# A change to a kernel

A Trainium2 kernel in Tile for eight cores. Each change is traced through the code before it is run; then its result is given, and at the end why.

## The reference

~~~python
import numpy as np
import jax
import jax.numpy as jnp
def _softmax(x, axis=-1):
    return jax.nn.softmax(x, axis=axis)
def _gelu(x):
    return jax.nn.gelu(x, approximate=True)
def _silu(x):
    return jax.nn.silu(x)
def _sigmoid(x):
    return jax.nn.sigmoid(x)
def _layernorm(x, axis=-1, eps=1e-05):
    m = jnp.mean(x, axis=axis, keepdims=True)
    v = jnp.var(x, axis=axis, keepdims=True)
    return (x - m) / jnp.sqrt(v + eps)
def _scatter_add(tgt, idx, src, axis=0):
    return tgt.at[idx].add(src)
def _segment_sum(src, seg, n):
    return jax.ops.segment_sum(src, seg, n)
kernel_name = 'mk_xattn_ffn_d1_seqx_r2_e051df'
def setup_float32(seed: int=0):
    np.random.seed(seed)
    _w = jnp.asarray
    def _rec_inputs():
        import jax
        import jax.numpy as jnp
        _rk = jax.random.key(0)
        x = -0.0002928 + 1 * jax.random.normal(jax.random.fold_in(_rk, 1), (8, 512, 512), jnp.float32)
        _lenS = 512 - jax.random.randint(jax.random.fold_in(_rk, 7), (8,), 0, max(1, 512 // 4) + 1, jnp.int32)
        _lenS2 = 512 - jax.random.randint(jax.random.fold_in(_rk, 8), (8,), 0, max(1, 512 // 4) + 1, jnp.int32)
        _ctx_1024P = jax.random.normal(jax.random.fold_in(_rk, 11), (8, 16, 512), jnp.float32)
        _ctx_1024c = jax.random.dirichlet(jax.random.fold_in(_rk, 511), 0.3 * jnp.ones((16,), jnp.float32), (8, 512))
        _ctx_1024t = jnp.einsum('bsk,bkd->bsd', _ctx_1024c, _ctx_1024P)
        _ctx_1024t = _ctx_1024t * jax.lax.rsqrt(jnp.mean(jnp.square(_ctx_1024t)) + 1e-12) * 0.953939
        ctx_1024 = -1.39393e-06 + 0.999914 * (_ctx_1024t + 0.3 * jax.random.normal(jax.random.fold_in(_rk, 611), (8, 512, 512), jnp.float32))
        return (x, ctx_1024)
    x, ctx_1024 = _rec_inputs()
    def _L0_xattn_setup():
        import jax, jax.numpy as jnp
        import numpy as np
        D_MODEL = 512
        NUM_HEADS = 16
        HEAD_DIM = D_MODEL // NUM_HEADS
        def _split_heads(x):
            B, S, D = x.shape
            return x.reshape(B, S, NUM_HEADS, HEAD_DIM).transpose(0, 2, 1, 3)
        key = jax.random.key(0)
        ks = jax.random.split(key, 11)
        B, S, D = (2, 1024, D_MODEL)
        scale = 1.0 / np.sqrt(D)
        inp = {'q': jax.random.normal(ks[0], (B, S, D), dtype=jnp.float32), 'k': jax.random.normal(ks[1], (B, S, D), dtype=jnp.float32), 'v': jax.random.normal(ks[2], (B, S, D), dtype=jnp.float32), 'Wq': jax.random.normal(ks[3], (D, D), dtype=jnp.float32) * scale, 'bq': jnp.zeros((D,), dtype=jnp.float32), 'Wk': jax.random.normal(ks[4], (D, D), dtype=jnp.float32) * scale, 'bk': jnp.zeros((D,), dtype=jnp.float32), 'Wv': jax.random.normal(ks[5], (D, D), dtype=jnp.float32) * scale, 'bv': jnp.zeros((D,), dtype=jnp.float32), 'Wo': jax.random.normal(ks[6], (D, D), dtype=jnp.float32) * scale, 'bo': jnp.zeros((D,), dtype=jnp.float32)}
        return inp
    _L0_xattn_all = _L0_xattn_setup()
    _L0_xattn_in = {k: v for k, v in _L0_xattn_all.items() if k in ('Wq', 'bq', 'Wk', 'bk', 'Wv', 'bv', 'Wo', 'bo')}
    del _L0_xattn_all
    def _L0_ffn_setup():
        import jax, jax.numpy as jnp
        import numpy as np
        D_MODEL, D_FF, RANK = (512, 2048, 128)
        B, S = (4, 2048)
        key = jax.random.key(0)
        ks = jax.random.split(key, 7)
        return {'x': jax.random.normal(ks[0], (B, S, D_MODEL), dtype=jnp.float32), 'U1': jax.random.normal(ks[1], (D_MODEL, RANK), dtype=jnp.float32) * 0.02, 'V1': jax.random.normal(ks[2], (RANK, D_FF), dtype=jnp.float32) * 0.02, 'b1': jnp.zeros((D_FF,), dtype=jnp.float32), 'U2': jax.random.normal(ks[3], (D_FF, RANK), dtype=jnp.float32) * 0.02, 'V2': jax.random.normal(ks[4], (RANK, D_MODEL), dtype=jnp.float32) * 0.02, 'b2': jnp.zeros((D_MODEL,), dtype=jnp.float32)}
    _L0_ffn_all = _L0_ffn_setup()
    _L0_ffn_in = {k: v for k, v in _L0_ffn_all.items() if k in ('U1', 'V1', 'b1', 'U2', 'V2', 'b2')}
    del _L0_ffn_all
    return {'x': x, 'ctx_1024': ctx_1024, 'L0_xattn_Wq': _L0_xattn_in['Wq'], 'L0_xattn_bq': _L0_xattn_in['bq'], 'L0_xattn_Wk': _L0_xattn_in['Wk'], 'L0_xattn_bk': _L0_xattn_in['bk'], 'L0_xattn_Wv': _L0_xattn_in['Wv'], 'L0_xattn_bv': _L0_xattn_in['bv'], 'L0_xattn_Wo': _L0_xattn_in['Wo'], 'L0_xattn_bo': _L0_xattn_in['bo'], 'L0_ffn_U1': _L0_ffn_in['U1'], 'L0_ffn_V1': _L0_ffn_in['V1'], 'L0_ffn_b1': _L0_ffn_in['b1'], 'L0_ffn_U2': _L0_ffn_in['U2'], 'L0_ffn_V2': _L0_ffn_in['V2'], 'L0_ffn_b2': _L0_ffn_in['b2']}
def reference_float32(x, ctx_1024, L0_xattn_Wq, L0_xattn_bq, L0_xattn_Wk, L0_xattn_bk, L0_xattn_Wv, L0_xattn_bv, L0_xattn_Wo, L0_xattn_bo, L0_ffn_U1, L0_ffn_V1, L0_ffn_b1, L0_ffn_U2, L0_ffn_V2, L0_ffn_b2):
    import jax
    import jax.numpy as jnp
    def _L0_xattn_ref(q, k, v, Wq, bq, Wk, bk, Wv, bv, Wo, bo):
        import jax, jax.numpy as jnp
        import numpy as np
        D_MODEL = 512
        NUM_HEADS = 16
        HEAD_DIM = D_MODEL // NUM_HEADS
        def _split_heads(x):
            B, S, D = x.shape
            return x.reshape(B, S, NUM_HEADS, HEAD_DIM).transpose(0, 2, 1, 3)
        B, S, D = q.shape
        qh = _split_heads(q @ Wq.T + bq)
        kh = _split_heads(k @ Wk.T + bk)
        vh = _split_heads(v @ Wv.T + bv)
        scores = jnp.einsum('bhqd,bhkd->bhqk', qh, kh) / jnp.sqrt(jnp.asarray(HEAD_DIM, dtype=qh.dtype))
        causal = jnp.tril(jnp.ones((S, S), dtype=bool))
        scores = jnp.where(causal[None, None], scores, -jnp.inf)
        attn = jax.nn.softmax(scores, axis=-1)
        out = jnp.einsum('bhqk,bhkd->bhqd', attn, vh)
        out = out.transpose(0, 2, 1, 3).reshape(B, S, D)
        return out @ Wo.T + bo
    def _L0_ffn_ref(x, U1, V1, b1, U2, V2, b2):
        import jax, jax.numpy as jnp
        import numpy as np
        D_MODEL, D_FF, RANK = (512, 2048, 128)
        B, S = (4, 2048)
        P = jnp.einsum('bsd,dr->bsr', x, U1)
        H = jax.nn.gelu(jnp.einsum('bsr,rf->bsf', P, V1) + b1)
        Q = jnp.einsum('bsf,fr->bsr', H, U2)
        return jnp.einsum('bsr,rd->bsd', Q, V2) + b2
    x = x + _L0_xattn_ref(_layernorm(x, axis=-1), ctx_1024, ctx_1024, L0_xattn_Wq, L0_xattn_bq, L0_xattn_Wk, L0_xattn_bk, L0_xattn_Wv, L0_xattn_bv, L0_xattn_Wo, L0_xattn_bo)
    x = x + _L0_ffn_ref(_layernorm(x, axis=-1), L0_ffn_U1, L0_ffn_V1, L0_ffn_b1, L0_ffn_U2, L0_ffn_V2, L0_ffn_b2)
    return x
_drawn_inputs = setup_float32
def setup_float32(seed=0):
    import zlib
    import numpy as np
    out = dict(_drawn_inputs(seed))
    spreads = {'L0_xattn_bq': (0.0, 0.402),
     'L0_xattn_bk': (0.0, 2.0),
     'L0_xattn_bv': (0.0, 0.1),
     'L0_xattn_bo': (0.0, 0.1),
     'L0_ffn_b1': (0.0, 0.8),
     'L0_ffn_b2': (0.0, 0.8)}
    factors = {'L0_ffn_U1': 6.204, 'L0_ffn_V1': 6.204, 'L0_ffn_U2': 4.451, 'L0_ffn_V2': 4.654}
    for name, (base, spread) in spreads.items():
        noise = np.random.default_rng([zlib.crc32(name.encode()), seed]).standard_normal(out[name].shape)
        drawn = base * np.exp(spread * noise) if base else spread * noise
        out[name] = jnp.asarray(drawn.astype(out[name].dtype))
    for name, factor in factors.items():
        out[name] = (out[name] * factor).astype(out[name].dtype)
    return out
def setup_inputs():
    return {k: jnp.asarray(v).astype(jnp.bfloat16) for k, v in setup_float32(0).items()}
def reference(**inputs):
    out = reference_float32(**{k: v.astype(jnp.float32) for k, v in inputs.items()})
    return jax.tree.map(lambda v: v.astype(jnp.bfloat16), out)
~~~

## The kernel

This version passes the check below.

~~~python
import math
import concourse.bass as bass
import concourse.tile as tile
from concourse import mybir
from concourse.libnrt import PhysicalAddress, logical_to_physical_core_id
from concourse.masks import make_identity
from concourse.replica_groups import get_dma_mask_from_physical
BF = mybir.dt.bfloat16
F32 = mybir.dt.float32
ALU = mybir.AluOpType
ACTF = mybir.ActivationFunctionType
POOL = mybir.EngineType.Pool
SP = mybir.EngineType.SP
ENGINES = {
    mybir.EngineType.PE, mybir.EngineType.Activation, mybir.EngineType.DVE, mybir.EngineType.Pool, mybir.EngineType.SP,
}
EPS = 1e-5
MOST = 1e30
def input_shard_spec():
    return {
        "x": (("core_a", "core_b", "hbm"), None, None),
        "ctx_1024": (("core_a", "core_b", "hbm"), None, None),
    }
def _phys(arm, rank):
    return logical_to_physical_core_id(arm.logical - arm.logical % 8 + rank, arm.node_id_4)
def kernel(tc, ins, outs):
    nc = tc.nc
    x, ctx = ins["x"], ins["ctx_1024"]
    Wq, bq = ins["L0_xattn_Wq"], ins["L0_xattn_bq"]
    Wk, bk = ins["L0_xattn_Wk"], ins["L0_xattn_bk"]
    Wv, bv = ins["L0_xattn_Wv"], ins["L0_xattn_bv"]
    Wo, bo = ins["L0_xattn_Wo"], ins["L0_xattn_bo"]
    U1, V1, b1 = ins["L0_ffn_U1"], ins["L0_ffn_V1"], ins["L0_ffn_b1"]
    U2, V2, b2 = ins["L0_ffn_U2"], ins["L0_ffn_V2"], ins["L0_ffn_b2"]
    out = outs[0]
    scale = 1.0 / math.sqrt(32.0)
    with (
        tc.sbuf_pool(name="const", bufs=1) as cp,
        tc.sbuf_pool(name="work", bufs=3) as wp,
        tc.sbuf_pool(name="pt", bufs=4) as ptp,
        tc.psum_pool(name="ps", bufs=3) as psm,
    ):
        ctxT = cp.tile([128, 4, 512], BF, name="ctxT")
        wkT = cp.tile([128, 4, 512], BF, name="wkT")
        wqT = cp.tile([128, 4, 512], BF, name="wqT")
        wvT = cp.tile([128, 4, 512], BF, name="wvT")
        woT = cp.tile([128, 4, 512], BF, name="woT")
        xs = cp.tile([128, 4, 512], BF, name="xs")
        brow = cp.tile([24, 128], BF, name="brow")
        b1p = cp.tile([128, 128], BF, name="b1p")
        ind = cp.tile([128, 4, 4, 128], BF, name="ind")
        bvb = cp.tile([128, 512], BF, name="bvb")
        bob = cp.tile([128, 512], BF, name="bob")
        b2b = cp.tile([128, 512], BF, name="b2b")
        u1 = cp.tile([128, 4, 128], BF, name="u1")
        v1 = cp.tile([128, 2048], BF, name="v1")
        u2 = cp.tile([128, 16, 128], BF, name="u2")
        v2 = cp.tile([128, 512], BF, name="v2")
        ident = cp.tile([128, 128], BF, name="ident")
        mhalf = cp.tile([128, 4], F32, name="mhalf")
        zero = cp.tile([128, 512], BF, name="zero")
        junk = cp.tile([128, 8], F32, name="junk")
        vext = cp.tile([128, 4, 16, 33], BF, name="vext")
        bcol = cp.tile([128, 24], F32, name="bcol")
        xn = cp.tile([128, 4, 512], BF, name="xn")
        xnT = cp.tile([128, 4, 512], BF, name="xnT")
        mv = cp.tile([128, 4, 2], F32, name="mv")
        rstd = cp.tile([128, 4], F32, name="rstd")
        st = cp.tile([128, 4, 6], F32, name="st")
        KT = cp.tile([128, 4, 512], BF, name="KT")
        QT = cp.tile([128, 4, 512], BF, name="QT")
        xb = cp.tile([128, 4, 512], F32, name="xb")
        attnT = cp.tile([128, 4, 512], BF, name="attnT")
        res = cp.tile([128, 4, 512], BF, name="res")
        rl = cp.tile([128, 2, 4, 8, 1], F32, name="rl")
        x1 = cp.tile([128, 4, 512], F32, name="x1")
        x1b = cp.tile([128, 4, 512], F32, name="x1b")
        xn2 = cp.tile([128, 4, 512], BF, name="xn2")
        xn2T = cp.tile([128, 4, 4, 128], BF, name="xn2T")
        mv2 = cp.tile([128, 4, 2], F32, name="mv2")
        st2 = cp.tile([128, 4, 6], F32, name="st2")
        rs2 = cp.tile([128, 4], F32, name="rs2")
        P1 = cp.tile([128, 512], BF, name="P1")
        HT = cp.tile([128, 16, 512], BF, name="HT")
        Q2 = cp.tile([128, 512], BF, name="Q2")
        okm = cp.tile([128, 64], F32, name="okm")
        okn = cp.tile([128, 1], F32, name="okn")
        okb = cp.tile([128, 1], BF, name="okb")
        ones = cp.tile([128, 1], BF, name="ones")
        flag = cp.tile([1, 16], F32, name="flag")
        flags = cp.tile([1, 8, 16], F32, name="flags")
        fsum = cp.tile([1, 1], F32, name="fsum")
        fint = cp.tile([1, 1], mybir.dt.int32, name="fint")
        recv = [cp.tile([128, 7, 512], BF, name=f"recv{i}") for i in range(4)]
        def bcast(v):
            return v.rearrange("(o d) -> o d", o=1).broadcast_to([128, 512])
        def transposed(dst, src, lo, hi):
            nc.sync.dma_start_transpose(out=dst[:, :, lo:hi], in_=src[lo:hi, :])
        sched = tc.manual_schedule(engines=ENGINES)
        sched.__enter__()
        nc.vector.memset(b1p[:], 0.0)
        xr = x[0].rearrange("(a p) d -> p a d", p=128)
        nc.sync.dma_start(out=xs[:, 0:2], in_=xr[:, 0:2])
        nc.scalar.dma_start(out=brow[0:4, :], in_=bq.rearrange("(a b) -> a b", b=128))
        nc.scalar.dma_start(out=brow[4:8, :], in_=bk.rearrange("(a b) -> a b", b=128))
        nc.scalar.dma_start(out=brow[8:24, :], in_=b1.rearrange("(a b) -> a b", b=128))
        nc.scalar.dma_start(out=b1p[0:16, :], in_=b1.rearrange("(a b) -> a b", b=128))
        transposed(ctxT, ctx[0], 0, 256)
        transposed(wkT, Wk, 0, 256)
        transposed(wqT, Wq, 0, 256)
        nc.scalar.dma_start(out=bvb[:], in_=bcast(bv))
        nc.sync.dma_start(out=xs[:, 2:4], in_=xr[:, 2:4])
        transposed(wkT, Wk, 256, 512)
        transposed(wqT, Wq, 256, 512)
        transposed(wvT, Wv, 0, 512)
        transposed(ctxT, ctx[0], 256, 512)
        transposed(woT, Wo, 0, 512)
        nc.sync.dma_start(out=bob[:], in_=bcast(bo))
        nc.sync.dma_start(out=u1[:], in_=U1.rearrange("(a p) r -> p a r", p=128))
        nc.sync.dma_start(out=v1[:], in_=V1[:, :])
        nc.sync.dma_start(out=u2[:], in_=U2.rearrange("(a p) r -> p a r", p=128))
        nc.sync.dma_start(out=v2[:], in_=V2[:, :])
        nc.sync.dma_start(out=b2b[:], in_=bcast(b2))
        nc.vector.memset(zero[:], 0.0)
        nc.vector.memset(junk[:], 0.0)
        nc.scalar.activation(out=junk[:], in_=junk[:], func=ACTF.Exp, scale=1.0)
        make_identity(nc, ident[:])
        nc.gpsimd.memset(mhalf[:], -0.5)
        nc.gpsimd.memset(ones[:], 1.0)
        nc.gpsimd.memset(vext[:, :, :, 32:33], 1.0)
        nc.gpsimd.memset(ind[:], 0.0)
        nc.gpsimd.affine_select(
            out=ind[:], in_=ind[:], pattern=[[-4, 4], [-1, 4], [0, 128]], base=0, channel_multiplier=1,
            compare_op=ALU.not_equal, fill=1.0,
        )
        for _ in range(12):
            w = psm.tile([128, 512], F32, name="warm", tag="m")
            nc.tensor.matmul(w[:], lhsT=zero[:, 0:128], rhs=zero[:], start=True, stop=True)
        def ln1(h):
            a2 = slice(2 * h, 2 * h + 2)
            for a in (2 * h, 2 * h + 1):
                nc.vector.bn_stats(out=st[:, a, :], in_=xs[:, a, :])
            for a in (2 * h, 2 * h + 1):
                nc.vector.bn_aggr(out=mv[:, a, :], in_=st[:, a, :])
            nc.vector.tensor_scalar(out=rstd[:, a2], in0=mv[:, a2, 1], scalar1=EPS, scalar2=None, op0=ALU.add)
            nc.gpsimd.tensor_tensor(out=rstd[:, a2], in0=rstd[:, a2], in1=mhalf[:, 0:2], op=ALU.pow)
        def ln1_apply(h):
            for a in (2 * h, 2 * h + 1):
                nc.vector.tensor_scalar(
                    out=xn[:, a, :], in0=xs[:, a, :], scalar1=mv[:, a, 0:1], scalar2=rstd[:, a : a + 1],
                    op0=ALU.subtract, op1=ALU.mult,
                )
        def x_transpose(a):
            pt = psm.tile([128, 4, 128], BF, name="ptx", tag="m")
            for d in range(4):
                nc.tensor.transpose(pt[:, d, :], xn[:, a, d * 128 : (d + 1) * 128], ident[:])
            nc.vector.tensor_copy(out=xnT[:, :, a * 128 : (a + 1) * 128], in_=pt[:])
        def proj(g, h, wT, src, dst, bofs, eng):
            p = psm.tile([128, 256], F32, name="pp", tag="m")
            cols = slice(h * 256, h * 256 + 256)
            for d in range(4):
                nc.tensor.matmul(
                    p[:], lhsT=wT[:, d, g * 128 : (g + 1) * 128], rhs=src[:, d, cols], start=(d == 0), stop=(d == 3)
                )
            bias = bcol[:, bofs + g : bofs + g + 1]
            if eng == "act":
                nc.scalar.activation(out=dst[:, g, cols], in_=p[:], func=ACTF.Identity, bias=bias, scale=1.0)
            else:
                nc.vector.tensor_scalar(out=dst[:, g, cols], in0=p[:], scalar1=bias, scalar2=None, op0=ALU.add)
        def K(g, h, eng="dve"):
            proj(g, h, wkT, ctxT, KT, 4, eng)
        def Q(g, h, eng="dve"):
            proj(g, h, wqT, xnT, QT, 0, eng)
        def V(kb):
            p = psm.tile([128, 16, 32], F32, name="pv", tag="m")
            for d in range(4):
                nc.tensor.matmul(
                    p[:], lhsT=ctxT[:, d, kb * 128 : (kb + 1) * 128], rhs=wvT[:, d, :], start=(d == 0), stop=(d == 3)
                )
            nc.vector.tensor_tensor(
                out=vext[:, kb, :, 0:32], in0=p[:], in1=bvb[:].rearrange("p (h e) -> p h e", e=32), op=ALU.add
            )
        po = [None] * 4
        pool = {"m": psm}
        def O(i, ds):
            q = slice(i * 128, (i + 1) * 128)
            if ds[0] == 0:
                po[i] = pool["o3" if i == 3 else "m"].tile(
                    [128, 512], F32, name="po", tag="q" if i == 3 else "m"
                )
            for d in ds:
                nc.tensor.matmul(po[i][:], lhsT=attnT[:, d, q], rhs=woT[:, d, :], start=(d == 0), stop=(d == 3))
        def res1(i):
            nc.vector.tensor_tensor(out=x1[:, i, :], in0=po[i][:], in1=xb[:, i, :], op=ALU.add)
        def ln2(i):
            nc.vector.bn_stats(out=st2[:, i, :], in_=x1[:, i, :])
            nc.vector.bn_aggr(out=mv2[:, i, :], in_=st2[:, i, :])
            r = rs2[:, i : i + 1]
            nc.vector.tensor_scalar(out=r, in0=mv2[:, i, 1:2], scalar1=EPS, scalar2=None, op0=ALU.add)
            nc.gpsimd.tensor_tensor(out=r, in0=r, in1=mhalf[:, 0:1], op=ALU.pow)
        def norm(i):
            nc.vector.tensor_scalar(
                out=xn2[:, i, :], in0=x1[:, i, :], scalar1=mv2[:, i, 0:1], scalar2=rs2[:, i : i + 1],
                op0=ALU.subtract, op1=ALU.mult,
            )
        def add_b2(i):
            nc.gpsimd.tensor_tensor(out=x1b[:, i, :], in0=x1[:, i, :], in1=b2b[:], op=ALU.add)
        def add_bo(a):
            nc.gpsimd.tensor_tensor(out=xb[:, a, :], in0=xs[:, a, :], in1=bob[:], op=ALU.add)
        def up_t(i):
            tp = psm.tile([128, 4, 128], BF, name="tpx", tag="m")
            for d in range(4):
                nc.tensor.transpose(tp[:, d, :], xn2[:, i, d * 128 : (d + 1) * 128], ident[:])
            nc.vector.tensor_copy(out=xn2T[:, i], in_=tp[:])
        def up(i):
            pu = psm.tile([128, 128], F32, name="pu", tag="m")
            for d in range(4):
                nc.tensor.matmul(pu[:], lhsT=u1[:, d, :], rhs=xn2T[:, i, d, :], start=(d == 0), stop=(d == 3))
            nc.vector.tensor_copy(out=P1[:, i * 128 : (i + 1) * 128], in_=pu[:])
        def hidden(i, cs, fold=True):
            c = slice(i * 128, (i + 1) * 128)
            for f4 in cs:
                ph = pool["h"].tile([128, 4, 128], F32, name="ph", tag="h")
                if fold:
                    nc.tensor.matmul(ph[:], lhsT=b1p[:], rhs=ind[:, f4], start=True, stop=False)
                for f in range(4):
                    ft = f4 * 4 + f
                    nc.tensor.matmul(
                        ph[:, f, :], lhsT=v1[:, ft * 128 : (ft + 1) * 128], rhs=P1[:, c],
                        start=not fold, stop=(f == 3 or not fold),
                    )
                if fold:
                    nc.scalar.activation(
                        out=HT[:, f4 * 4 : f4 * 4 + 4, c], in_=ph[:], func=ACTF.Gelu_apprx_tanh, scale=1.0
                    )
                else:
                    for f in range(4):
                        ft = f4 * 4 + f
                        nc.scalar.activation(
                            out=HT[:, ft, c], in_=ph[:, f, :], func=ACTF.Gelu_apprx_tanh,
                            bias=bcol[:, 8 + ft : 9 + ft], scale=1.0,
                        )
        def down(i):
            c = slice(i * 128, (i + 1) * 128)
            pq = psm.tile([128, 128], F32, name="pq", tag="m")
            for ft in range(16):
                nc.tensor.matmul(pq[:], lhsT=u2[:, ft, :], rhs=HT[:, ft, c], start=(ft == 0), stop=(ft == 15))
            nc.vector.tensor_copy(out=Q2[:, c], in_=pq[:])
        def fin(i):
            py = psm.tile([128, 512], F32, name="py", tag="m")
            nc.tensor.matmul(py[:], lhsT=Q2[:, i * 128 : (i + 1) * 128], rhs=v2[:], start=True, stop=True)
            nc.vector.tensor_tensor(out=res[:, i, :], in0=py[:], in1=x1b[:, i, :], op=ALU.add)
        def health():
            r = rl[:].rearrange("p a g c e -> p (a g c e)")
            nc.vector.tensor_scalar(out=okm[:], in0=r, scalar1=1.0 / MOST, scalar2=None, op0=ALU.is_ge)
            nc.vector.scalar_tensor_tensor(
                out=okm[:], in0=r, scalar=MOST, in1=okm[:], op0=ALU.is_le, op1=ALU.mult
            )
            nc.vector.reduce_sum(out=okn[:], in_=okm[:], axis=mybir.AxisListType.X)
            nc.vector.tensor_copy(out=okb[:], in_=okn[:])
            p = psm.tile([1, 1], F32, name="pk", tag="m")
            nc.tensor.matmul(p[:], lhsT=okb[:], rhs=ones[:], start=True, stop=True)
            nc.vector.tensor_scalar(
                out=flag[:], in0=p[:].broadcast_to([1, 16]), scalar1=-1.0, scalar2=8192.0, op0=ALU.mult, op1=ALU.add
            )
        PTT = {}
        layout = {
            (0, 0): [(0, 0, 0), (1, 128, 256)],
            (1, 0): [(2, 256, 0), (3, 384, 256)],
            (1, 1): [(0, 256, 0), (1, 256, 256)],
        }
        with (
            tc.psum_pool(name="pscore", bufs=1) as pss,
            tc.psum_pool(name="po", bufs=1) as pso,
        ):
            def S(g, h, r=0):
                if r == 0:
                    PTT[g, h] = ptp.tile([128, 4, 896 if h else 384], BF, name=f"pt{h}", tag=f"pt{h}")
                base, width = (384, 512) if r else (0, 384)
                s = pss.tile([128, 4, 512], F32, name="s", tag="s")
                hi = 256 * (h + 1)
                for kb, q0, o in layout[h, r]:
                    for j in range(4):
                        nc.tensor.matmul(
                            s[:, j, o : o + hi - q0],
                            lhsT=KT[32 * j : 32 * j + 32, g, kb * 128 : (kb + 1) * 128],
                            rhs=QT[32 * j : 32 * j + 32, g, q0:hi],
                            start=True, stop=True,
                        )
                P = PTT[g, h]
                nc.scalar.activation(
                    out=P[:, :, base : base + width], in_=s[:, :, 0:width], func=ACTF.Exp, scale=scale
                )
                if r == 0:
                    for o in (0, 256):
                        diag = P[:, :, o : o + 128]
                        nc.gpsimd.affine_select(
                            out=diag, in_=diag, pattern=[[0, 4], [1, 128]], base=0, channel_multiplier=-1,
                            compare_op=ALU.is_ge, fill=0.0,
                        )
            def AV(g, h):
                ob = pso.tile([128, 264], F32, name="ob", tag="ob")
                P = PTT[g, h]
                for b in range(2):
                    at = [(0, b * 128)] if h == 0 else [(2, b * 128)]
                    if b == 1:
                        at.append((2 * h + 1, 256))
                    if h == 1:
                        at += [(0, 384 + b * 128), (1, 640 + b * 128)]
                    for j in range(4):
                        c = (b * 4 + j) * 33
                        for n, (kb, q) in enumerate(at):
                            nc.tensor.matmul(
                                ob[:, c : c + 33], lhsT=P[:, j, q : q + 128], rhs=vext[:, kb, 4 * g + j, :],
                                start=(n == 0), stop=(n == len(at) - 1),
                            )
                a = wp.tile([128, 8, 32], BF, name="at")
                o3 = ob[:].rearrange("p (h e) -> p h e", e=33)
                r = rl[:, h, g]
                nc.vector.reciprocal(out=r, in_=o3[:, :, 32:33])
                nc.vector.tensor_tensor(out=a[:], in0=o3[:, :, 0:32], in1=r.broadcast_to([128, 8, 32]), op=ALU.mult)
                return a
            def T(g, h, a):
                tp = psm.tile([128, 2, 128], BF, name="tpa", tag="m")
                af = a[:].rearrange("p (b h) e -> p b (h e)", b=2)
                for b in range(2):
                    nc.tensor.transpose(tp[:, b, :], af[:, b, :], ident[:])
                nc.vector.tensor_copy(
                    out=attnT[:, g, h * 256 : h * 256 + 256].rearrange("p (b q) -> p b q", b=2), in_=tp[:]
                )
            ln1(0)
            ln1_apply(0)
            x_transpose(0)
            x_transpose(1)
            pt0 = psm.tile([128, 24], BF, name="pt0", tag="m")
            nc.tensor.transpose(pt0[:], brow[:], ident[0:24, 0:24])
            nc.vector.tensor_copy(out=bcol[:], in_=pt0[:])
            K(0, 0, "act")
            K(1, 0, "act")
            Q(0, 0)
            ln1(1)
            S(0, 0)
            Q(1, 0)
            K(2, 0)
            ln1_apply(1)
            S(1, 0)
            Q(2, 0)
            K(3, 0)
            x_transpose(2)
            x_transpose(3)
            S(2, 0)
            Q(3, 0)
            V(0)
            S(3, 0)
            K(0, 1)
            Q(0, 1)
            V(1)
            S(0, 1, 0)
            K(1, 1)
            Q(1, 1)
            a0 = AV(0, 0)
            S(0, 1, 1)
            a1 = AV(1, 0)
            V(2)
            T(0, 0, a0)
            add_bo(0)
            S(1, 1, 0)
            a2 = AV(2, 0)
            T(1, 0, a1)
            V(3)
            S(1, 1, 1)
            a3 = AV(3, 0)
            K(2, 1)
            Q(2, 1)
            T(2, 0, a2)
            add_bo(1)
            S(2, 1, 0)
            T(3, 0, a3)
            K(3, 1)
            Q(3, 1)
            a0 = AV(0, 1)
            S(2, 1, 1)
            O(0, range(4))
            res1(0)
            ln2(0)
            T(0, 1, a0)
            add_bo(2)
            S(3, 1, 0)
            a1 = AV(1, 1)
            O(1, range(4))
            norm(0)
            res1(1)
            add_bo(3)
            S(3, 1, 1)
            T(1, 1, a1)
            up_t(0)
            a2 = AV(2, 1)
            ln2(1)
            up(0)
            T(2, 1, a2)
            norm(1)
            O(2, range(3))
            up_t(1)
            a3 = AV(3, 1)
            up(1)
        with (
            tc.psum_pool(name="ph", bufs=4, reuse_waits="tile") as phh,
            tc.psum_pool(name="pq", bufs=1, reuse_waits="tile") as pqp,
        ):
            pool["h"], pool["o3"] = phh, pqp
            add_b2(0)
            add_b2(1)
            hidden(0, [0, 1], False)
            T(3, 1, a3)
            O(3, range(3))
            O(2, [3])
            O(3, [3])
            res1(2)
            ln2(2)
            res1(3)
            norm(2)
            ln2(3)
            hidden(0, [2, 3], False)
            hidden(1, [0, 1, 2], False)
            down(0)
            health()
            up_t(2)
            norm(3)
            fin(0)
            hidden(1, [3], False)
            up(2)
            up_t(3)
            hidden(2, [0])
            up(3)
            hidden(2, [1])
            add_b2(2)
            add_b2(3)
            hidden(2, [2])
            down(1)
            hidden(2, [3])
            fin(1)
            hidden(3, [0, 1])
            down(2)
            hidden(3, [2])
            fin(2)
            hidden(3, [3])
            down(3)
            fin(3)
        def gather(cc):
            for arm in tc.SwitchCoreId([POOL, SP], n=256):
                me = arm.logical % 8
                root = PhysicalAddress.from_phys(_phys(arm, 0), arm.node_id_4)
                if me == 0:
                    cc.wait_entry_barrier(synchronizes=[r[:] for r in recv])
                    inc = sum(
                        bin(get_dma_mask_from_physical(_phys(arm, r), arm.pa.phys)).count("1") for r in range(1, 8)
                    )
                    for i in range(4):
                        rows = slice(i * 128, (i + 1) * 128)
                        nc.sync.dma_start(out=out[0, rows, :], in_=res[:, i, :])
                        cc.wait_inc(cc.sems[i], inc, acquire=[recv[i][:]])
                        nc.sync.dma_start(out=out[1:8, rows, :].rearrange("r p d -> p r d"), in_=recv[i][:])
                else:
                    for i in range(4):
                        cc.remote_dma(
                            recv[i][:, me - 1, :], res[:, i, :], remote_sem=cc.sems[i],
                            pid=root.pnc, routing_id=root.rid,
                            dma_engine_mask=get_dma_mask_from_physical(arm.pa.phys, root.phys),
                        )
        groups = [list(range(8))]
        with tc.collective(replica_groups=groups, shared_outs=[flags[:]] + [r[:] for r in recv], sems=5) as cc:
            cc.remote_dma_broadcast_einops(flags[:], flag[:], remote_sem=cc.sems[4], repeat="R p f -> S p R f")
            cc.wait_inc(cc.sems[4], 16, acquire=[flags[:]])
            gather(cc)
        nc.vector.reduce_sum(out=fsum[:], in_=flags[:, :, 0], axis=mybir.AxisListType.X)
        nc.vector.tensor_scalar(out=fint[:], in0=fsum[:], scalar1=0.5, scalar2=None, op0=ALU.is_ge)
        bad = nc.values_load(fint[0:1, 0:1], min_val=0, max_val=1)
        with tc.If(bad != 0, preferred_fallthrough_block=False):
            with (
                tc.psum_pool(name="fs", bufs=1) as fs,
                tc.psum_pool(name="fo", bufs=1) as fo,
            ):
                for b in range(4):
                    nk = (b + 1) * 128
                    qs = slice(b * 128, nk)
                    row = wp.tile([128, 16, 32], BF, name="row")
                    for g in range(4):
                        sc = fs.tile([128, 4, 512], F32, name="sc", tag="s")
                        for j in range(4):
                            nc.tensor.matmul(
                                sc[:, j, 0:nk], lhsT=QT[32 * j : 32 * j + 32, g, qs],
                                rhs=KT[32 * j : 32 * j + 32, g, 0:nk], start=True, stop=True,
                            )
                        sm = x1b
                        nc.vector.tensor_copy(out=sm[:, :, 0:nk], in_=sc[:, :, 0:nk])
                        nc.gpsimd.affine_select(
                            out=sm[:, :, qs], in_=sm[:, :, qs], pattern=[[0, 4], [-1, 128]], base=0,
                            channel_multiplier=1, compare_op=ALU.is_ge, fill=-3e38,
                        )
                        mx = wp.tile([128, 4], F32, name="mx")
                        nc.vector.reduce_max(out=mx[:], in_=sm[:, :, 0:nk], axis=mybir.AxisListType.X)
                        nc.vector.tensor_tensor(
                            out=sm[:, :, 0:nk], in0=sm[:, :, 0:nk],
                            in1=mx[:].rearrange("p (h o) -> p h o", o=1).broadcast_to([128, 4, nk]),
                            op=ALU.subtract,
                        )
                        pr = xn2
                        nc.scalar.activation(out=pr[:, :, 0:nk], in_=sm[:, :, 0:nk], func=ACTF.Exp, scale=scale)
                        ob = fo.tile([128, 4, 33], F32, name="fob", tag="o")
                        for j in range(4):
                            tp = psm.tile([128, 4, 128], BF, name="ftp", tag="m")
                            for kb in range(b + 1):
                                nc.tensor.transpose(tp[:, kb, :], pr[:, j, kb * 128 : (kb + 1) * 128], ident[:])
                            pT = wp.tile([128, 4, 128], BF, name="pT")
                            nc.vector.tensor_copy(out=pT[:, 0 : b + 1], in_=tp[:, 0 : b + 1])
                            for kb in range(b + 1):
                                nc.tensor.matmul(
                                    ob[:, j, :], lhsT=pT[:, kb, :], rhs=vext[:, kb, 4 * g + j, :],
                                    start=(kb == 0), stop=(kb == b),
                                )
                        r = wp.tile([128, 4, 1], F32, name="fr")
                        nc.vector.reciprocal(out=r[:], in_=ob[:, :, 32:33])
                        nc.vector.tensor_tensor(
                            out=row[:, 4 * g : 4 * g + 4, :], in0=ob[:, :, 0:32], in1=r[:].broadcast_to([128, 4, 32]),
                            op=ALU.mult,
                        )
                    tp = psm.tile([128, 4, 128], BF, name="ftr", tag="m")
                    rf = row[:].rearrange("p (g h) e -> p g (h e)", g=4)
                    for g in range(4):
                        nc.tensor.transpose(tp[:, g, :], rf[:, g, :], ident[:])
                    nc.vector.tensor_copy(out=attnT[:, :, qs], in_=tp[:])
            with (
                tc.psum_pool(name="fh", bufs=4) as fh,
                tc.psum_pool(name="fq", bufs=1) as fq,
            ):
                pool["h"], pool["o3"] = fh, fq
                for i in range(4):
                    O(i, range(4))
                    res1(i)
                    ln2(i)
                    add_b2(i)
                    norm(i)
                    up_t(i)
                    up(i)
                    hidden(i, range(4))
                    down(i)
                    fin(i)
            with tc.collective(replica_groups=groups, shared_outs=[r[:] for r in recv], sems=4) as cc:
                gather(cc)
        sched.__exit__(None, None, None)
~~~

## The check

Each version is built for the chip and then run in the instruction-level simulator with its race detector on. The run must end, and the outputs must be finite and agree with the reference within bounds. A version can fail by a data race, a semaphore race, a deadlock, NaN or inf, wrong values, a read of memory that it has not written, or a refusal by the build. The simulator fills memory that was never written with NaN and refuses most reads of bytes that still belong to an earlier tile. Tile gives a tile its slot at its first write; tiles of one tag take their slots in the order in which the code first writes them, while other ready work may be reordered; a deadlock over slots is found when the kernel is built.

## Change 1, to the kernel above

~~~diff
--- before.py
+++ after.py
@@ -289,7 +289,7 @@
                         )
                 P = PTT[g, h]
                 nc.scalar.activation(
-                    out=P[:, :, base : base + width], in_=s[:, :, 0:width], func=ACTF.Exp, scale=scale
+                    out=P[:, :, base : base + width], in_=s[:, :, 0:width], func=ACTF.Exp, scale=scale * 1.3
                 )
                 if r == 0:
                     for o in (0, 256):
~~~

### Trace

1. The diff has one hunk, in `S(g, h, r)`. The exponential activation that reads PSUM tile `s` and writes `P[:, :, base : base + width]` takes `scale=scale * 1.3` in place of `scale=scale`. Buffers, banks, tags, shapes, indices and semaphores are as before; the operand is still a Python float immediate.

2. Legality. `scale = 1.0 / math.sqrt(32.0)` = 0.17678; times 1.3 gives 0.22981. ScalarE computes `func(scale * in + bias)` with scale as an immediate, so a different float is an equally legal operand. No space, dependency or instruction count moves, which leaves values as the only thing that can alter.

3. Does some other line compensate for the factor? The scores are `KT` times `QT`. `KT` comes from `proj(g, h, wkT, ctxT, KT, 4, eng)` with `scale=1.0` or a plain add of bias; `QT` comes the same way from `wqT` and `xnT`. Neither divides by 1.3. After the exponential, `AV` multiplies by `vext` and divides by column 32, the sum of weights from `memset(vext[:, :, :, 32:33], 1.0)`. Normalising by the sum cancels a common factor on the weights, but an exponent factor turns each weight w into w^1.3, which the division does not cancel. The softmax is therefore taken at temperature 1/1.3 on every head, row and block.

4. Is the result of this path used? `AV` gives `a`, `T` writes it to `attnT`, `O` multiplies by `woT`, `res1` adds it into `x1`, and `fin` writes `res`, which `gather` sends to `out`. The fallback under `tc.If(bad != 0...)` still has `scale=scale` and would recompute `attnT` and `res`, so whether it fires matters.

5. When does `bad` become 1? `health()` counts the reciprocals in `rl` between 1/MOST = 1e-30 and 1e30; 64 per partition times 128 partitions is 8192, and the flag is 8192 minus the count. `okb` in bf16 holds 64 exactly. A row sum must therefore exceed 1e30 or fall below 1e-30 to set it, meaning an exponent near ±69.

6. How large are the logits? `xn` has unit variance; `Wq` has entries of deviation 1/sqrt(512), so a q entry has variance about 1, plus `bq` with spread 0.402: about 1.16. The context has mean square about 0.954² + 0.09 = 1.0, so a k entry has variance about 1 plus `bk` spread 2.0 squared: about 5. A raw dot over 32 entries has deviation about sqrt(32 × 1.16 × 5) = 13.6; multiplied by 0.17678 it is 2.4, and by 0.22981 it is 3.1. Extremes of five or six deviations reach 15 to 19, far from 69. The flag stays 0, `fsum` is 0, and the fallback is not taken. Nor does any exponential overflow fp32 or bf16, so no inf arises.

7. How big is the change in the output? Much of the score spread comes from `bk`: q·bk is the same for all keys of a query, and softmax removes it. The part that varies over keys has deviation about sqrt(32 × 1.16 × 1) × 0.177 = 1.08. That corrects step 6's number for this purpose: the effective logit deviation goes from about 1.08 to about 1.40.

8. Effect on attention: the values have deviation about 1, and context rows share 16 prototypes, so keys are correlated with values only by chance of the projections. For a row with many keys, weights exp(1.08 z) normalised have effective count n·exp(-1.17), about n/3.2; at 1.40 it is n/7.1. The tilted mean of the values moves by roughly 0.3 times the score-value covariance, and the low-rank context (16 prototypes, dirichlet 0.3) makes that movement not average away with n. A typical attention entry has size a few tenths, and its change is around 0.1.

9. Does that show against x? The residual `x` has deviation 1. After `woT` the change is still near 0.1 per entry, and it then passes through the second layernorm and the FFN, whose factors 6.2, 6.2, 4.45 and 4.65 enlarge that branch. bf16 rounding error is around 0.004 relative, so the discrepancy is well over ten times rounding. The check's exact bounds are not printed. Row 0 of each batch, with one key, is unaffected; nearly all the others are altered.

10. Weighing: no ordering, memory or build question arises, since only an immediate differs. The one fault is a wrong softmax temperature that no line undoes and that the health flag cannot detect. It is certain on every schedule, finite, and should exceed any bound tight enough for bf16 work. The remaining doubt is a loose tolerance. The forecast is wrong values.

Verdict before the run: it gives wrong values (chance of passing: 8 in 100).

### Result

The version gave wrong values.

~~~text
AssertionError: relative error 7.653597e-02 > 2e-2
assert 0.07653597318659934 < 0.02
~~~

## Why change 1 failed

Another version passed the same check. Against the failing version (the hunks that bear on the fault; 4 others are left out):

~~~diff
--- before.py
+++ after.py
@@ -289,7 +293,7 @@
                         )
                 P = PTT[g, h]
                 nc.scalar.activation(
-                    out=P[:, :, base : base + width], in_=s[:, :, 0:width], func=ACTF.Exp, scale=scale * 1.3
+                    out=P[:, :, base : base + width], in_=s[:, :, 0:width], func=ACTF.Exp, scale=scale
                 )
                 if r == 0:
                     for o in (0, 256):
~~~

The activation in `S` is the only line that turns scores into attention weights on the main path, and with `scale=scale * 1.3` it computes exp(1.3·s/√32) instead of exp(s/√32). ScalarE evaluates `func(scale * in + bias)`, so the factor sits inside the exponent: each weight w becomes w^1.3. The division in `AV` by the row sum, which the ones column of `vext` forms, cancels only a common factor on the weights, so the softmax stays sharper than the reference. It reaches `attnT`, then `x1`, then `res` and `out`; row 0 of each batch, with a single key, is exempt.

`health()` tests only whether the reciprocals lie between 1/MOST and MOST, so a wrong temperature with ordinary sums leaves the flag at 0. The fallback, which keeps `scale=scale`, is then not taken. The message agrees: finite values, relative error 7.65e-2 against 2e-2.

The repair's line `func=ACTF.Exp, scale=scale` restores the reference's 1/√32 and cures the fault. The rule comes from the reference code and the Trainium skill's page on ScalarE. A chip would compute the same wrong weights, so it would be harmed too.

The trace in hindsight. The forecast was right. Step 3 decided it: the normaliser cannot cancel a factor in the exponent, with step 5 showing why the fallback does not rescue the result.

Step 8's "effective count n·exp(-1.17), about n/3.2; at 1.40 it is n/7.1" holds for Gaussian logits: 1.08² = 1.17 and exp(1.96) = 7.1. Its "around 0.1" for the attention change was an estimate with no computation behind it, as was step 9's use of it; the run gives only 0.0765 relative error at the output.

The logit sizes in steps 6 and 7 treat projection entries as independent, which is a guess. The result settles step 10's open doubt about a loose tolerance: the bound is 2e-2. That the fallback stayed untaken is likely, since it would have recomputed with the unchanged scale.

To carry over. When a constant inside a softmax's exponent changes, check whether a compensating factor exists in the score projections; dividing by the row sum does not cancel it, and a range test on that sum does not detect it.
